# A change to a kernel

A Trainium2 kernel in Tile. Each change is traced through the code before it is run; then its result is given, and at the end why.

## The reference

~~~python
import numpy as np
import jax
import jax.numpy as jnp
def _softmax(x, axis=-1):
    return jax.nn.softmax(x, axis=axis)
def _gelu(x):
    return jax.nn.gelu(x, approximate=True)
def _silu(x):
    return jax.nn.silu(x)
def _sigmoid(x):
    return jax.nn.sigmoid(x)
def _layernorm(x, axis=-1, eps=1e-05):
    m = jnp.mean(x, axis=axis, keepdims=True)
    v = jnp.var(x, axis=axis, keepdims=True)
    return (x - m) / jnp.sqrt(v + eps)
def _scatter_add(tgt, idx, src, axis=0):
    return tgt.at[idx].add(src)
def _segment_sum(src, seg, n):
    return jax.ops.segment_sum(src, seg, n)
kernel_name = 'mk_pixart_seq_d1_seqx_r4_8f379d'
def setup_inputs(seed: int=0):
    np.random.seed(seed)
    _w = jnp.asarray
    def _rec_inputs():
        import jax
        import jax.numpy as jnp
        _rk = jax.random.key(seed)
        x = -0.0003929 + 0.9999 * jax.random.normal(jax.random.fold_in(_rk, 1), (8, 512, 256), jnp.float32)
        _lenS = 512 - jax.random.randint(jax.random.fold_in(_rk, 7), (8,), 0, max(1, 512 // 4) + 1, jnp.int32)
        _lenS2 = 64 - jax.random.randint(jax.random.fold_in(_rk, 8), (8,), 0, max(1, 64 // 4) + 1, jnp.int32)
        cond_1024 = 0.00782532 + 1.00527 * jax.random.normal(jax.random.fold_in(_rk, 11), (8, 256), jnp.float32)
        _ctx_1024P = jax.random.normal(jax.random.fold_in(_rk, 12), (8, 16, 256), jnp.float32)
        _ctx_1024c = jax.random.dirichlet(jax.random.fold_in(_rk, 512), 0.3 * jnp.ones((16,), jnp.float32), (8, 64))
        _ctx_1024t = jnp.einsum('bsk,bkd->bsd', _ctx_1024c, _ctx_1024P)
        _ctx_1024t = _ctx_1024t * jax.lax.rsqrt(jnp.mean(jnp.square(_ctx_1024t)) + 1e-12) * 0.953939
        ctx_1024 = -0.000761806 + 0.999296 * (_ctx_1024t + 0.3 * jax.random.normal(jax.random.fold_in(_rk, 612), (8, 64, 256), jnp.float32))
        return (x, cond_1024, ctx_1024)
    x, cond_1024, ctx_1024 = _rec_inputs()
    def _L0_xcond_setup():
        import jax, jax.numpy as jnp
        import numpy as np
        H = 256
        RH = 2 * H
        E = 3
        B, T, P = (8, 512, 64)
        LN_EPS = 1e-05
        def _layer_norm(x, gamma, beta):
            mu = jnp.mean(x, axis=-1, keepdims=True)
            var = jnp.mean(jnp.square(x - mu), axis=-1, keepdims=True)
            return (x - mu) * jax.lax.rsqrt(var + LN_EPS) * gamma + beta
        key = jax.random.key(seed)
        ks = jax.random.split(key, 24)
        s = lambda fan_in: 1.0 / np.sqrt(fan_in)
        inp = {'mix_hidden_states': jax.random.normal(ks[0], (B, T, H), jnp.float32), 'global_anchor': jax.random.normal(ks[1], (B, H), jnp.float32), 'prototype_bank': jax.random.normal(ks[2], (B, P, H), jnp.float32), 'ln_gamma': jnp.ones((H,), jnp.float32), 'ln_beta': jnp.zeros((H,), jnp.float32), 'Wq': jax.random.normal(ks[3], (H, H), jnp.float32) * s(H), 'Wk': jax.random.normal(ks[4], (H, H), jnp.float32) * s(H), 'Wv': jax.random.normal(ks[5], (H, H), jnp.float32) * s(H), 'router_W': jax.random.normal(ks[6], (3 * H, E), jnp.float32) * s(3 * H), 'router_b': jnp.zeros((E,), jnp.float32), 'e_w1': jax.random.normal(ks[7], (E, 3 * H, RH), jnp.float32) * s(3 * H), 'e_b1': jnp.zeros((E, RH), jnp.float32), 'e_w2': jax.random.normal(ks[8], (E, RH, H), jnp.float32) * s(RH), 'e_b2': jnp.zeros((E, H), jnp.float32), 'gate_w1': jax.random.normal(ks[9], (3 * H, H), jnp.float32) * s(3 * H), 'gate_b1': jnp.zeros((H,), jnp.float32), 'gate_w2': jax.random.normal(ks[10], (H, H), jnp.float32) * s(H), 'gate_b2': jnp.zeros((H,), jnp.float32), 'out_w': jax.random.normal(ks[11], (H, H), jnp.float32) * s(H), 'out_b': jnp.zeros((H,), jnp.float32)}
        return inp
    _L0_xcond_all = _L0_xcond_setup()
    _L0_xcond_in = {k: v for k, v in _L0_xcond_all.items() if k in ('ln_gamma', 'ln_beta', 'Wq', 'Wk', 'Wv', 'router_W', 'router_b', 'e_w1', 'e_b1', 'e_w2', 'e_b2', 'gate_w1', 'gate_b1', 'gate_w2', 'gate_b2', 'out_w', 'out_b')}
    del _L0_xcond_all
    return {'x': x, 'cond_1024': cond_1024, 'ctx_1024': ctx_1024, 'L0_xcond_ln_gamma': _L0_xcond_in['ln_gamma'], 'L0_xcond_ln_beta': _L0_xcond_in['ln_beta'], 'L0_xcond_Wq': _L0_xcond_in['Wq'], 'L0_xcond_Wk': _L0_xcond_in['Wk'], 'L0_xcond_Wv': _L0_xcond_in['Wv'], 'L0_xcond_router_W': _L0_xcond_in['router_W'], 'L0_xcond_router_b': _L0_xcond_in['router_b'], 'L0_xcond_e_w1': _L0_xcond_in['e_w1'], 'L0_xcond_e_b1': _L0_xcond_in['e_b1'], 'L0_xcond_e_w2': _L0_xcond_in['e_w2'], 'L0_xcond_e_b2': _L0_xcond_in['e_b2'], 'L0_xcond_gate_w1': _L0_xcond_in['gate_w1'], 'L0_xcond_gate_b1': _L0_xcond_in['gate_b1'], 'L0_xcond_gate_w2': _L0_xcond_in['gate_w2'], 'L0_xcond_gate_b2': _L0_xcond_in['gate_b2'], 'L0_xcond_out_w': _L0_xcond_in['out_w'], 'L0_xcond_out_b': _L0_xcond_in['out_b']}
def reference(x, cond_1024, ctx_1024, L0_xcond_ln_gamma, L0_xcond_ln_beta, L0_xcond_Wq, L0_xcond_Wk, L0_xcond_Wv, L0_xcond_router_W, L0_xcond_router_b, L0_xcond_e_w1, L0_xcond_e_b1, L0_xcond_e_w2, L0_xcond_e_b2, L0_xcond_gate_w1, L0_xcond_gate_b1, L0_xcond_gate_w2, L0_xcond_gate_b2, L0_xcond_out_w, L0_xcond_out_b):
    import jax
    import jax.numpy as jnp
    def _L0_xcond_ref(mix_hidden_states, global_anchor, prototype_bank, ln_gamma, ln_beta, Wq, Wk, Wv, router_W, router_b, e_w1, e_b1, e_w2, e_b2, gate_w1, gate_b1, gate_w2, gate_b2, out_w, out_b):
        import jax, jax.numpy as jnp
        import numpy as np
        H = 256
        RH = 2 * H
        E = 3
        B, T, P = (8, 512, 64)
        LN_EPS = 1e-05
        def _layer_norm(x, gamma, beta):
            mu = jnp.mean(x, axis=-1, keepdims=True)
            var = jnp.mean(jnp.square(x - mu), axis=-1, keepdims=True)
            return (x - mu) * jax.lax.rsqrt(var + LN_EPS) * gamma + beta
        x = mix_hidden_states
        nx = _layer_norm(x, ln_gamma, ln_beta)
        q = nx @ Wq
        k = prototype_bank @ Wk
        v = prototype_bank @ Wv
        scores = jnp.einsum('bth,bph->btp', q, k) * H ** (-0.5)
        weights = jax.nn.softmax(scores, axis=-1)
        evidence = jnp.einsum('btp,bph->bth', weights, v)
        anchor = jnp.broadcast_to(global_anchor[:, None, :], nx.shape)
        combined = jnp.concatenate([nx, evidence, anchor], axis=-1)
        router_logits = combined @ router_W + router_b
        router_probs = jax.nn.softmax(router_logits, axis=-1)
        h = jax.nn.silu(jnp.einsum('btc,ecr->bter', combined, e_w1) + e_b1)
        expert_out = jnp.einsum('bter,erh->bteh', h, e_w2) + e_b2
        routed = jnp.sum(expert_out * router_probs[..., None], axis=-2)
        g = jax.nn.sigmoid(jax.nn.silu(combined @ gate_w1 + gate_b1) @ gate_w2 + gate_b2)
        refined_delta = g * (routed @ out_w + out_b)
        return x + refined_delta
    x = _L0_xcond_ref(x, cond_1024, ctx_1024, L0_xcond_ln_gamma, L0_xcond_ln_beta, L0_xcond_Wq, L0_xcond_Wk, L0_xcond_Wv, L0_xcond_router_W, L0_xcond_router_b, L0_xcond_e_w1, L0_xcond_e_b1, L0_xcond_e_w2, L0_xcond_e_b2, L0_xcond_gate_w1, L0_xcond_gate_b1, L0_xcond_gate_w2, L0_xcond_gate_b2, L0_xcond_out_w, L0_xcond_out_b)
    return x
_drawn_inputs = setup_inputs
def setup_inputs(seed=0):
    import zlib
    import numpy as np
    out = dict(_drawn_inputs(seed))
    spreads = {'L0_xcond_ln_gamma': (1.0, 0.2),
     'L0_xcond_ln_beta': (0.0, 0.622),
     'L0_xcond_router_b': (0.0, 0.8),
     'L0_xcond_e_b1': (0.0, 0.41),
     'L0_xcond_e_b2': (0.0, 0.1),
     'L0_xcond_gate_b1': (0.0, 0.8),
     'L0_xcond_gate_b2': (0.0, 0.8),
     'L0_xcond_out_b': (0.0, 0.1)}
    factors = {}
    for name, (base, spread) in spreads.items():
        noise = np.random.default_rng([zlib.crc32(name.encode()), seed]).standard_normal(out[name].shape)
        drawn = base * np.exp(spread * noise) if base else spread * noise
        out[name] = jnp.asarray(drawn.astype(out[name].dtype))
    for name, factor in factors.items():
        out[name] = (out[name] * factor).astype(out[name].dtype)
    return out
~~~

## The kernel

This version passes the check below. Parts that the changes do not touch are left out, as marked.

~~~python
from contextlib import ExitStack
import concourse.bass as bass
import concourse.tile as tile
from concourse import mybir
from concourse.masks import make_identity
from concourse._compat import with_exitstack
F32 = mybir.dt.float32
AF = mybir.ActivationFunctionType
ALU = mybir.AluOpType
AX = mybir.AxisListType
PSUM = bass.MemoryType.PSUM
@with_exitstack
# ... lines 13 to 36 left out
):
    nc = tc.nc
    P = 128
    B, T, H = x.shape
    CT = context.shape[1]
    E, C3, RH = e_w1.shape
    KH = H // P
    NT = T // P
    RC = RH // P
    NE = E * RC
# ... lines 47 to 49 left out
    ED = E - 1
    NP = B // 2
    LN_EPS = 1e-5
    SCALE = float(H) ** -0.5
    const = ctx.enter_context(tc.tile_pool(name="const", bufs=1))
    dram = ctx.enter_context(tc.tile_pool(name="dram", bufs=2, space=bass.MemoryType.DRAM))
    setup = ctx.enter_context(tc.tile_pool(name="setup", bufs=2))
    xpool = ctx.enter_context(tc.tile_pool(name="xpool", bufs=2))
    npool = ctx.enter_context(tc.tile_pool(name="npool", bufs=2))
    work = ctx.enter_context(tc.tile_pool(name="work", bufs=2))
# ... lines 60 to 79 left out
    def gpsimd_behind(column):
        nc.gpsimd.tensor_copy(behind_t, column)
# ... lines 82 to 84 left out
    TB = 32
    NH = T // 2
    NJ = NH // TB
# ... lines 88 to 102 left out
    def load_x_blocks(b):
        S["xb", b] = xpool.tile([P, KH, T], F32, tag="xb", name=f"xb_{b}")
# ... lines 105 to 141 left out
    for src, n in (
        (e_b1.rearrange("e (c p) -> (e c) p", p=P), NE),
        (gate_b1.rearrange("(c p) -> c p", p=P), KH),
        (ln_gamma.rearrange("(c p) -> c p", p=P), KH),
        (ln_beta.rearrange("(c p) -> c p", p=P), KH),
        (gate_b2.rearrange("(c p) -> c p", p=P), KH),
# ... lines 148 to 168 left out
    S1, S2, S4 = range(3)
    def load_first(g, part):
        src, n = (e_w1[g], RH) if g < E else (gate_w1, H)
# ... lines 172 to 177 left out
    def load_anchor(g):
        src = e_w1[g] if g < E else gate_w1
        nc.sync.dma_start(wa[g], rows_of(src[anchor, :]))
    def combine(a, sums, add):
        (a11, a12), (a21, a22) = a
        s1, s2, s4 = sums
        add(s1, a21, a22, ALU.add)
        add(s2, s1, a11, ALU.subtract)
        add(a21, a11, a21, ALU.subtract)
        add(s4, a12, s2, ALU.subtract)
# ... lines 188 to 209 left out
    QB = 32
# ... lines 211 to 229 left out
        for _ in range(n):
# ... lines 231 to 298 left out
    def router_anchor():
# ... lines 300 to 309 left out
        dst = rrow.rearrange("e (i j) -> e j i", i=2)
        src = ps[:ED, :B].rearrange("e (j i) -> e j i", i=2)
        nc.scalar.activation(dst, src, AF.Identity, bias=rb_c[:, 0:1])
# ... lines 313 to 345 left out
    def turned(ps, rows_of_k, weights, first):
        for k in range(KH):
            w = weights[:, k, :].rearrange("p (c i f) -> p i c f", i=P // QB, f=QB)
            for i in range(P // QB):
                dst = ps[i * QB : (i + 1) * QB, first : first + weights.shape[2] // (P // QB)]
# ... lines 351 to 364 left out
        blocks = work.tile([P, KH, T], F32, tag="xg", name="ar_blocks", bufs=1)[:, 0, :]
# ... lines 366 to 379 left out
    w2o = const.tile([P, NE, H], F32, tag="w2o", name="w2o")
    w2s = const.tile([P, 3, NE // 2, P], F32, tag="w2s", name="w2s")
    HC = P // 2
    wsub = const.tile([P, 2, 3, E, HC], F32, tag="wsub", name="wsub")
# ... lines 384 to 390 left out
    def load_blocks(dst, src, halved=0):
        for k, plane in enumerate(dst):
            for i in range(P // TB):
                lo = k * P + i * TB
                n = NH if k * (P // TB) + i < halved else T
                for t in range(0, T, n):
                    nc.sync.dma_start(
                        plane[i * TB : (i + 1) * TB, t : t + n].rearrange("r (j c) -> r j c", c=TB),
                        src[t : t + n, lo : lo + TB].rearrange("(j r) c -> r j c", r=TB),
# ... lines 400 to 403 left out
    def load_second(e):
        if e + 1 < E:
            block = xpool.tile([P, KH, RH], F32, tag="xb", name=f"w2_{e}")
            w2[e] = [block[:, k, :] for k in range(KH)]
        else:
            block = wsub.rearrange("p a s e c -> p (a s e c)")
            w2[e] = [block[:, k * RH : (k + 1) * RH] for k in range(KH)]
        load_blocks(w2[e], e_w2[e])
    def transpose_second(u):
        e, i = u // 2, 2 * (u % 2)
        if u == 0:
            w2["T"] = [
                work.tile([P, T], F32, tag="r22", name="w2T_0", bufs=1),
                work.tile([P, 2, NJ, TB], F32, tag="w", name="w2T_1", bufs=1).rearrange(
# ... lines 418 to 420 left out
        for k in range(KH):
            nc.vector.transpose(
                w2["T"][u % 2][:, k * H : (k + 1) * H], w2[e][k][:, i * P : (i + 2) * P]
            )
    def second_layer(u):
        e, i = u // 2, 2 * (u % 2)
        ps = bank((4, 6, 7, 3)[u % 4], f"ps_w2o_{u}")
        for d in range(2):
            for k in range(KH):
                c = k * H + d * P
                nc.tensor.matmul(
                    ps[:, d * H : (d + 1) * H], w2["T"][u % 2][:, c : c + P], ow_sb[:, k, :],
                    start=(k == 0), stop=(k == KH - 1),
                )
        c = e * RC + i
        nc.scalar.copy(w2o[:, c : c + 2, :].rearrange("p c n -> p (c n)"), ps)
        if i:
# ... lines 438 to 481 stand in the diff
        (b11, b12), (b21, b22) = sub_blocks(j, p)
        t1, t2 = S["sub", j][p]
        return {
            1: (a11, b11), 2: (a12, b21), 3: (s4, b22), 4: (a22, b21),
            5: (s1, t1), 6: (s2, t2), 7: (a21, b12),
        }[n]
    def combine_second(e):
        a = w2o[:, e * RC : (e + 1) * RC, :].rearrange("p (q k) (i c) -> p q k i c", k=2, i=2)
        combine(
            [[a[:, :, k, i, :] for k in range(2)] for i in range(2)],
            [w2s[:, s, e * RC // 2 : (e + 1) * RC // 2, :] for s in (S1, S2, S4)],
            nc.gpsimd.tensor_tensor,
        )
    def second_bias():
        nc.vector.tensor_copy(b2o, ar["b2"].rearrange("p (i e) -> p i e", e=QB)[:, :, :E])
        for i in range(KH):
            nc.vector.tensor_scalar(
                b2o[:, i, 1:], b2o[:, i, 1:], b2o[:, i, 0:1], None, ALU.subtract
            )
        nc.vector.tensor_tensor(b2o[:, :, 0], b2o[:, :, 0], ob_c, ALU.add)
    S = {}
    def statistics(b, t0, t1):
        j, i = b // 2, b % 2
        if b % 2 == 0 and t0 == 0:
            S["mv", j] = work.tile([P, 2, NT, nc.vector.BN_AGGR_DIM], F32, tag="mv", name=f"mv_{j}")
            S["sd", j] = work.tile([P, 2, NT], F32, tag="sd", name=f"sd_{j}")
        for t in range(t0, t1):
            st = work.tile([P, nc.vector.BN_STATS_DIM], F32, tag="st", name=f"st_{b}_{t}")
# ... lines 510 to 513 left out
    def normalize(b, t0=0, t1=NT):
        mv, sd = (S[n, b // 2][:, b % 2] for n in ("mv", "sd"))
        if t0 == 0:
            S["rstd", b] = work.tile([P, NT], F32, tag="rstd", name=f"rstd_{b}")
# ... lines 518 to 520 left out
        for t in range(t0, t1):
            nc.vector.tensor_scalar(
                xn[:, t, :], x_sb[b][:, t, :], mv[:, t, 0:1], rstd[:, t : t + 1], ALU.subtract, ALU.mult
            )
        S["xn", b] = xn
    def scale_x(dst, k, src, vector):
        if vector:
            nc.vector.tensor_scalar(
                dst, src, gamma_c[:, k : k + 1], beta_c[:, k : k + 1], ALU.mult, ALU.add
# ... lines 530 to 573 left out
    def regroup_x(b):
        xg = work.tile([P, KH, T], F32, tag="xg", name=f"xg_{b}", bufs=1)
        load_blocks([xg[:, k, :] for k in range(KH)], S["xd", b // 2][b % 2])
        S["xg", b] = xg
    def transpose_blocks(b):
        xg = S.pop(("xg", b))
        nxT = npool.tile([P, KH, T], F32, tag="nxT", name=f"nxT_{b}")
        S["nxT", b] = nxT
        for k in range(KH):
            nc.vector.transpose(nxT[:, k, :], xg[:, k, :])
            scale_x(nxT[:, k, :], k, nxT[:, k, :], False)
    def combine_x(j, engine, ts=range(4)):
        b11, b21, b12, b22 = (S["nxT", 2 * j + i][:, k, :] for i in range(2) for k in range(KH))
        if 0 in ts:
            S["T", j] = work.tile([P, 3, T], F32, tag="T", name=f"T_{j}", bufs=1)
        t1, t2, t4 = (S["T", j][:, i, :] for i in range(3))
        t3 = b12
        for i, (dst, p, q) in enumerate(((t1, b12, b11), (t2, b22, t1), (t3, b22, b12), (t4, b21, t2))):
            if i in ts:
                engine.tensor_tensor(dst, p, q, ALU.subtract)
    def scores(j):
        ps = misc(f"ps_s_{j}")
        for g in range(2):
            for k in range(KH):
                for i, h in SIDES:
                    nc.tensor.matmul(
                        ps[side(i, h), g * NH : (g + 1) * NH],
                        mr[:, k, 2 * j + i, g * TB : (g + 1) * TB],
                        S["nxT", 2 * j + i][:, k, h * NH : (h + 1) * NH],
# ... lines 603 to 606 left out
    def exponents(j):
        ps = S.pop(("ps_s", j))
        w = work.tile([P, 2, NJ, TB], F32, tag="w", name=f"w_{j}", bufs=1)
        S["w", j] = w
        tokens = w.rearrange("p g j c -> p j g c")
        nc.vector.transpose(w.rearrange("p g j c -> p (g j c)"), ps)
        (nc.scalar.copy if j else nc.vector.tensor_copy)(logits(j)[:, 1, :], w[:, 0, :, 0])
        nc.vector.memset(w[:, 0, :, 0], 0.0)
        mx = work.tile([P, NJ], F32, tag="mx", name=f"mx_{j}")
        nc.vector.tensor_reduce(mx, tokens, AX.XY, ALU.max)
        sm = work.tile([P, NJ], F32, tag="sm", name=f"sm_{j}")
        S["sm", j] = sm
        if j == 0:
            nc.vector.tensor_tensor(w, w, by_token(mx), ALU.subtract)
            nc.scalar.activation(w, w, AF.Exp, scale=SCALE)
# ... lines 622 to 632 stand in the diff
        )
    def by_token(a):
        return a.unsqueeze(1).unsqueeze(3).to_broadcast([P, 2, NJ, TB])
    def softmax(j):
        w, sm = S["w", j], S.pop(("sm", j))
        rs = work.tile([P, NJ], F32, tag="rs", name=f"rs_{j}")
        nc.vector.reciprocal(rs, sm)
        nc.vector.tensor_tensor(w, w, by_token(rs), ALU.mult)
    def turn_weights(j):
        wT, w = work.tile([P, T], F32, tag="wT", name=f"wT_{j}", bufs=1), S["w", j]
        S["wT", j] = wT
        nc.vector.transpose(wT, w.rearrange("p g j c -> p (g j c)"))
        for i, h in SIDES:
            nc.vector.transpose(
                wT[side(i, 1 - h), h * NH : (h + 1) * NH],
                w[side(i, h), 1 - h, :, :].rearrange("p j c -> p (j c)"),
            )
    def evidence_logits(j):
        w, vr = S["w", j], S["vr", j]
        S["le", j] = le = work.tile([P, ED, NJ], F32, tag="le", name=f"le_{j}")
        for e in range(ED):
            pv = work.tile([P, 2, NJ, TB], F32, tag="pv", name=f"pv_{j}_{e}", bufs=1)
            nc.vector.tensor_tensor(
                pv, w, vr[:, e, :, :].unsqueeze(2).to_broadcast([P, 2, NJ, TB]), ALU.mult
# ... lines 657 to 660 left out
    def router_logits(j):
        lg, le = S["lg", j], S.pop(("le", j))
        nc.vector.tensor_tensor(
            lg[:, 1:, :], lg[:, 1:, :], rbias[:, j, :].unsqueeze(2).to_broadcast([P, ED, NJ]), ALU.add
        )
        nc.vector.tensor_tensor(lg[:, 1:, :], le, lg[:, 1:, :], ALU.add)
        mx = work.tile([P, NJ], F32, tag="rmx", name=f"rmx_{j}")
        nc.vector.tensor_reduce(mx, lg.rearrange("p e j -> p j e"), AX.X, ALU.max)
        nc.vector.tensor_tensor(
            lg, lg, mx.unsqueeze(1).to_broadcast([P, E, NJ]), ALU.subtract
        )
    def router_exp(j):
        S["ex", j] = work.tile([P, E, NJ], F32, tag="ex", name=f"ex_{j}")
        nc.scalar.activation(S["ex", j], S.pop(("lg", j)), AF.Exp)
    pr = const.tile([P, TB], F32, tag="pr", name="pr")
    nc.gpsimd.memset(pr, 0.0)
    def router(j):
        ex = S.pop(("ex", j))
        sm = work.tile([P, NJ], F32, tag="rsm", name=f"rsm_{j}")
# ... lines 680 to 686 left out
    def spread_probabilities(j):
# ... lines 688 to 696 left out
        rest = work.tile([P, 2, 2, ED, NH], F32, tag="pb", name=f"pb_{j}", bufs=1)
# ... lines 698 to 705 left out
    def probabilities(j, i, e):
        first, rest = S["pb", j]
        return rest[:, i, :, e - 1, :] if e else by_side(first[i])
    def by_side(flat):
        return flat.rearrange("p (h t) -> p h t", h=2)
    def value_weights(j, g, copy=nc.scalar.copy, whole=True):
        if ("vw", j) not in S and j > JS:
            S["vw", j] = w1[:, KH, :]
        elif ("vw", j) not in S:
            S["vw", j] = work.tile([P, R0 + ED], F32, tag="vw", name=f"vw_{j}", bufs=1)
        n0, n1 = (g * RH, (g + 1) * RH) if g < E else (G0, R0 + ED)
        vw = S["vw", j][:, n0:n1]
# ... lines 718 to 733 left out
    JS = NP - 2
    late_v = {}
    def block_rows(n):
# ... lines 737 to 739 left out
        if n is None:
            (a11, a12), (a21, a22) = v
            s1, s2, s4, s3 = free
# ... lines 743 to 767 left out
    def late_difference(part, n):
        ((b11, b12), (b21, b22)), ts = block_columns(part)
        t1, t2, t4 = (t.rearrange("p k b c -> p k (b c)") if len(t.shape) > 3 else t for t in ts)
        dst, p, m = ((t1, b12, b11), (t2, b22, t1), (b12, b22, b12), (t4, b21, t2))[n]
# ... lines 772 to 774 left out
    def late_product(part, n, ps, start=False):
        ((b11, b12), (b21, b22)), ts = block_columns(part)
        t1, t2, t4 = (t.rearrange("p k b c -> p k (b c)") if len(t.shape) > 3 else t for t in ts)
# ... lines 778 to 812 left out
    U, Z, Y = {}, {}, {}
# ... lines 814 to 816 left out
    def half_product(ps, lhsT, rhs, half, start, ts):
# ... lines 818 to 820 left out
        else:
# ... lines 822 to 826 left out
            group = f"half_{tag}_{finished[tag][1]}"
# ... lines 828 to 833 left out
    def read_bank(ps):
        last_half.pop(ps.name, None)
    def chunk(n, i, d):
# ... lines 837 to 839 left out
        return S["h", i, c // RC][:, c % RC, :]
    def silu(j, n, i, d, src=None):
        c = 2 * GROUPS[n] + d
        h = chunk(n, i, d)
        nc.scalar.activation(
            h, h if src is None else src, AF.Silu, bias=abias[:, c, 2 * j + i : 2 * j + i + 1]
        )
    def add(n, i, d, part):
        h = chunk(n, i, d)
        nc.vector.tensor_tensor(h, h, part, ALU.add)
    def keep_part(n, i, d, part):
        nc.scalar.copy(chunk(n, i, d), part)
    def hidden(j, q, k, i):
        return S["h", i, 2 * q // RC][:, (2 * q + k) % RC, :]
    def nx_factors(j, n, which):
        return nx_operands(j, n, which)[1:]
    def nx_operands(j, n, which):
        q = GROUPS[n]
        c = 2 * q
        A, Bx, T_ = S["nxT", 2 * j], S["nxT", 2 * j + 1], S["T", j]
        def a(k, d):
            return w1[:, k, (c + d) * P : (c + d + 1) * P]
        dst, lhsT, rhs = {
            1: (U, a(0, 0), A[:, 0, :]),
            2: (Y, a(1, 0), A[:, 1, :]),
            3: (Z, ws[:, S4, q, :], Bx[:, 1, :]),
            4: (U, a(1, 1), T_[:, 2, :]),
            5: (Z, ws[:, S1, q, :], T_[:, 0, :]),
            6: (U, ws[:, S2, q, :], T_[:, 1, :]),
            7: (U, a(0, 1), Bx[:, 0, :]),
        }[which]
# ... lines 871 to 876 stand in the diff
            b12 = hidden(j, q, 0, 1)
# ... lines 878 to 884 stand in the diff
            for step in steps.get(point, ()):
                step()
        for i in range(2):
            for k in range(KH):
                S["hg", i, k] = hpool.tile([P, T], F32, tag=f"hg{i}{k}", name=f"hg_{2 * j + i}_{k}")
        U[n], Z[n], Y[n] = (bank(i, f"ps_{u}_{j}_{n}") for i, u in ((0, "u"), (2, "z"), (3, "y")))
        nx_product(j, n, 1, True)
        keep_part(n, 0, 0, U[n])
        run(1)
        nx_product(j, n, 5, True)
# ... lines 895 to 906 left out
    SLOTS = (
        "Y.0 W.0 | vw",
# ... lines 909 to 919 left out
        "P6.2 P6.1 | g2 g3",
# ... lines 921 to 923 left out
        "Y.3 P6.2 | k11.1 nm1.2 nm1.3 xd1 xb0 xg xb1",
        "P7.1 P2.1 | w00.2 k10.2 lg0.0",
        "P5.3 P2.3 | a10.2",
        "P6.3 P7.1 | a00.1 s10.2 a00.3 k11.3",
        "P7.2 V.1 | a11.1 s00.1",
        "P1.4 P6.3 | w10.2 s00.3 w00.1",
        "Y.4 P7.2 | s11.1 w00.3 k10.3",
        "P1.6 P1.4 | a11.2",
# ... lines 932 to 965 left out
    LATE = (
# ... lines 967 to 970 left out
    HOME = {
# ... lines 972 to 1089 left out
    def half_layers(j):
        slots, late, home = (SLOTS, LATE, HOME) if j else (SLOTS_0, LATE_0, HOME_0)
        W = {}
        banks_of = {"U": U, "V": Z, "Y": Y, "Z": Z, "W": W}
        def target(kind, n):
            role = kind[0] if kind[0] != "P" else nx_role(kind)
            dst = banks_of[role]
# ... lines 1097 to 1104 left out
        def half(token, k):
            kind, n = token.split(".")
            n = int(n)
            dst, start = target(kind, n)
# ... lines 1109 to 1205 left out
    TOP, BOTTOM = row_half(0), row_half(1)
    LOW, HIGH = slice(0, NH), slice(NH, T)
# ... lines 1208 to 1223 left out
    def inner_weights(steps):
        wide, narrow = S["wi"]
        add = nc.vector.tensor_tensor
        for p, step in steps:
            a11, a12, a21, a22 = inner_factors(p)
            s1, s4 = wide[TOP, p - 2], wide[BOTTOM, p - 2]
            s2 = narrow[TOP if p == 2 else BOTTOM]
# ... lines 1231 to 1251 left out
    def inner_x(j, steps):
        x2, x3 = (S["nxT", 2 * j + i][:, 1, :] if ("nxT", 2 * j + i) in S else None for i in range(2))
        c1, c2, c3 = S["in"]
        sub = lambda dst, p, q: nc.vector.tensor_tensor(dst, p, q, ALU.subtract)
# ... lines 1256 to 1271 left out
    def inner_product(j, p, m, n):
        x = S["nxT", 2 * j + p - 2][:, 1, :]
        c1, c2, c3 = S["in"]
# ... lines 1275 to 1288 left out
    def last_half_layers(j):
# ... lines 1290 to 1347 left out
        def step(token):
# ... lines 1349 to 1358 left out
            if kind[:2] in ("cA", "ms", "va", "vb"):
# ... lines 1360 to 1365 left out
                elif kind[1] == "a":
                    nc.vector.tensor_tensor(h[:, 1, :], read(key)[:, LOW], h[:, 5, :], ALU.add)
                else:
                    u3 = read(key)[:, LOW].unsqueeze(1).to_broadcast([P, 2, NH])
                    nc.vector.tensor_tensor(h[:, 4:6, :], u3, h[:, 4:6, :], ALU.add)
# ... lines 1371 to 1384 left out
            elif kind[0] == "a":
                role = {"a00": "Y", "a11": "U", "a10": "Z"}[kind]
                add(n, int(kind[1]), int(kind[2]), read(f"{role}.{n}"))
            else:
                i, d = int(kind[1]), int(kind[2])
                src = {"s01": "U"}.get(kind) if not n else {"s00": "Y", "s10": "X", "s01": "U"}.get(kind)
                silu(j, n, i, d, None if src is None else read(f"{src}.{n}"))
        for e in range(E):
            for i in range(2):
                S["h", i, e] = h_tile(i, e, f"h_{2 * j + i}_{e}")
        for token in ORDER_3.split():
            step(token)
        S["late", j] = [lambda t=tokens: [step(x) for x in t.split()] for tokens in LATE_3]
    gate_sums = {}
    def gate_differences(j, steps=range(4)):
        (b11, b12), (b21, b22) = [[S["hg", i, k] for i in range(2)] for k in range(2)]
        if 0 in steps:
            gate_sums[j] = [
                work.tile([P, T], F32, tag=tag, name=f"g_{name}_{j}", bufs=n)
                for name, tag, n in (("t2", "r21", 1), ("t3", "yb", 2), ("t4", "yb", 2))
            ]
        t2, t3, t4 = gate_sums[j]
        todo = ((b12, b12, b11), (t2, b22, b12), (t3, t2, b11), (t4, b21, t2))
        for n in steps:
            dst, p, m = todo[n]
            nc.vector.tensor_tensor(dst, p, m, ALU.subtract)
    SUB_BANKS = ((0, 2, 7), (6, 7, 2), (0, 2, 4))
    def outputs(j, steps):
# ... lines 1413 to 1420 stand in the diff
        hg = [[S["hg", i, k] for i in range(2)] for k in range(2)]
        (b11, b12), (b21, b22) = hg
        gw = [[gw2_sb[:, k, i * P : (i + 1) * P] for k in range(2)] for i in range(2)]
        def scratch_x(tag):
            return work.tile([P, T], F32, tag=tag, name=f"g_{tag}_{j}", bufs=1)
        def gate(k, i, src, part=None):
            if part is not None:
# ... lines 1428 to 1437 stand in the diff
        product(u, gw[0][0], b11, start=True)
        product(z, gw2s[:, S1, :], b12, start=True)
        finish, finish_silu, weigh_last = S.pop(("late", j))
        finish()
        nc.scalar.copy(g1, u)
        nc.scalar.copy(g22, z)
        run("first")
        spares(6, 7, 4)
        product(y, gw[0][1], b21, start=True)
        product(u, gw2s[:, S2, :], t2)
        nc.scalar.copy(g2, u)
        finish_silu()
        gate(0, 0, g1, y)
        run("second")
        product(z, gw2s[:, S4, :], b22)
        gate(0, 1, g2, z)
        run("third")
        run("values")
        product(u, gw[1][0], t3)
# ... lines 1457 to 1462 stand in the diff
            return w2o[:, 2 * q + k, i * P : (i + 1) * P]
        def experts(ps, lhs, k, i, start=False):
            for q in range(NQ):
# ... lines 1466 to 1474 stand in the diff
                )
                nc.vector.tensor_tensor(d, p, m, ALU.subtract)
        def bias_sum(role, i, row):
            r = work.tile([P, T], F32, tag=role, name=f"{role}_{j}", bufs=1)
            nc.scalar.activation(
                by_side(r), probabilities(j, row, 1), AF.Identity, bias=b2o[:, i, 0:1],
                scale=b2o[:, i, 1:2],
            )
            for e in range(2, E):
                nc.vector.scalar_tensor_tensor(
                    by_side(r), probabilities(j, row, e), b2o[:, i, e : e + 1], by_side(r), ALU.mult, ALU.add
                )
            return r
        def keep(r, ps):
            nc.vector.tensor_tensor(r, r, ps, ALU.add)
        def store(yb, i, row, ts, queues):
            rows_out = out[2 * j + row, ts, :].rearrange("(j r) c -> r j c", r=TB)
            for m in range(P // TB):
                lo = i * P + m * TB
                queues[m % len(queues)].dma_start(
                    rows_out[:, :, lo : lo + TB],
# ... lines 1496 to 1508 stand in the diff
            yb = work.tile([P, T], F32, tag="yb", name=f"yb_{2 * j + row}_{i}")
            nc.vector.transpose(yb, xb)
            nc.vector.tensor_tensor(r, r, S["hg", row, i], ALU.mult)
            nc.vector.tensor_tensor(r, r, yb, ALU.add)
        def gated(ps, i, row, ts):
            g = S["hg", row, i][:, ts]
            nc.vector.tensor_tensor(g, ps, g, ALU.mult)
            return g
        def finish_late(r, ps, i, row):
            g = gated(ps, i, row, slice(0, T))
# ... lines 1519 to 1528 stand in the diff
                (3, 5): fifth[BOTTOM, HIGH],
                **{(2, n): chains[2][BOTTOM, LOW] for n in (1, 6, 7)},
                **{(3, n): chains[3][TOP, LOW] for n in (1, 6, 7)},
            }
            fresh = {(2, 1), (3, 1), (2, 2), (2, 3), (2, 4), (2, 5), (3, 5)}
            def pair(*which):
                todo = [(home[w], *sub_operands(j, *w), w in fresh) for w in which]
                for e in range(E):
                    for ps, lhs, rhs, first in todo:
                        product(ps, lhs[:, e, :], rhs[e], start=first and e == 0)
            def both(dst):
# ... lines 1540 to 1570 stand in the diff
            bias_sum(f"r{i + 1}{row + 1}", i, row) for i, row in ((0, 0), (1, 1), (0, 1), (1, 0))
        )
        ug = u
        u, y, z = (bank(i, f"ps_{n}2_{j}") for i, n in ((1, "u"), (3, "y"), (5, "z")))
        experts(u, lambda q: a(q, 0, 0), 0, 0, start=True)
        product(ug, gw[1][1], t4)
        gate(1, 0, ug)
        keep(r11, u)
        run("P1")
        experts(z, combo(S1), 0, 1, start=True)
        subtract((0, 1), ((1, 1), (0, 1)))
        keep(r22, z)
        run("P8")
# ... lines 1584 to 1609 stand in the diff
            run("P4")
            return
        def turn_rest(r):
            rest = work.tile([P, 2, NT, P], F32, tag="xg", name="rest", bufs=1)
            for n, part in enumerate((S["hg", 0, 0], r)):
                pt = misc(f"pt_rest_{n}")
                for t in range(NT):
                    ts = slice(t * P, (t + 1) * P)
                    nc.tensor.transpose(pt[:, ts], part[:, ts], ident)
                nc.scalar.copy(rest[:, n, :, :].rearrange("p t c -> p (t c)"), pt)
            return rest
        def token_experts(ps, t):
            for q in range(NQ):
                product(ps, hidden(j, q, 1, 0)[:, t * P : (t + 1) * P], a(q, 0, 1), start=q == 0)
        def finish_rows(y, rest, ps, t, queue):
            nc.vector.tensor_tensor(y, ps, rest[:, 0, t, :], ALU.mult)
            nc.vector.tensor_tensor(y, y, rest[:, 1, t, :], ALU.add)
            queue.dma_start(out[2 * j, t * P : (t + 1) * P, :P], y)
        subtract((0, 1), ((1, 0), (0, 1)))
        experts(z, combo(S4), 1, 1)
        finish_early(r11, 0, 0)
        finish_early(r21, 1, 0)
        finish(r12, z, 0, 1)
        experts(u, lambda q: a(q, 1, 0), 0, 0)
        finish(r22, u, 1, 1)
        rest = turn_rest(r11)
        experts(u, lambda q: a(q, 1, 1), 0, 1)
        tokens = [bank(b, f"ps_tokens_{b}")[:, :P] for b in (2, 0, 5, 3)]
        for t in range(NT):
            token_experts(tokens[t], t)
        finish_late(r21, u, 1, 0)
        y = work.tile([P, NT, P], F32, tag="yb", name="y_rows")
        for t in range(NT):
            finish_rows(y[:, t, :], rest, tokens[t], t, nc.sync if t % 2 else nc.scalar)
    with tc.manual_schedule(engines=None):
        ctx_rows = context.flatten_outer_dims().rearrange("(t p) d -> p t d", p=P)
        for d in range(2):
            half = slice(d * NX // 2, (d + 1) * NX // 2)
# ... lines 1648 to 1650 left out
        for dst, src in late_rows:
            nc.scalar.dma_start(dst, src)
# ... lines 1653 to 1728 left out
        late = []
        for j in range(NP):
            within, between = {}, {}
            def put(where, n, step, *args):
                where.setdefault(n, []).append(lambda: step(*args))
            spares(7, 5)
            if j == 0:
                spares(4, 5, 1)
                copies = []
                def value_product(g):
                    value_weights(0, g, lambda *args: copies.append(args), False)
                def copy_values():
                    nc.scalar.copy(*copies.pop(0))
# ... lines 1742 to 1751 left out
            elif j < JS:
                put(within, 3, value_weights, j, 1, nc.scalar.copy, False)
            elif j == JS:
# ... lines 1755 to 1759 left out
            if j + 1 < NP:
                b0, b1 = 2 * j + 2, 2 * j + 3
                if j + 2 < NP:
                    put(between, "P3", load_x, b0 + 2)
                    put(between, "P3", load_x, b1 + 2)
                else:
                    put(between, "first", inner_weights, ((3, 1), (2, 1), (2, 2), (2, 4)))
                    put(between, "second", inner_weights, ((3, 2), (2, 3)))
                    put(between, "third", inner_weights, ((3, 3), (3, 4)))
                    put(between, "P1", inner_x, j + 1, ("x1",))
                put(between, "begin", transpose_blocks, b0)
                put(between, "gate", regroup_x, b1)
                put(between, "values", value_weights, j + 1, E)
                put(between, "begin", store_router_rows, j + 1)
                put(between, "begin", spread_router_rows, j + 1)
# ... lines 1775 to 1782 stand in the diff
                if j + 1 == JS:
                    put(between, "P6", lambda: late.append(late[2]()))
                put(between, "P6", exponents, j + 1)
                if j + 1 == JS:
# ... lines 1787 to 1793 stand in the diff
                    def late_start():
                        late[:] = late_values(0, (0, 2, 4))
                    put(between, "P1", late_start)
                    put(between, "P5", lambda: late[0]())
                put(between, "P7", softmax, j + 1)
                if j + 1 < JS:
# ... lines 1800 to 1807 stand in the diff
            (half_layers if j + 1 < NP else last_half_layers)(j)
            outputs(j, between)
_INS = ["x", "cond_1024", "ctx_1024"] + [
    "L0_xcond_" + n
    for n in (
        "ln_gamma", "ln_beta", "Wq", "Wk", "Wv", "router_W", "router_b", "e_w1", "e_b1", "e_w2",
        "e_b2", "gate_w1", "gate_b1", "gate_w2", "gate_b2", "out_w", "out_b",
    )
]
_OUTS = [((8, 512, 256), "float32")]
def kernel(**inputs):
# ... lines 1819 to 1825 left out
    for name in _INS:
        a = _np.ascontiguousarray(inputs[name])
        arrays[f"in_{name}_dram"] = a
        args.append(nc.dram_tensor(f"in_{name}_dram", a.shape, _mybir.dt.from_np(a.dtype), kind="ExternalInput").ap())
    for i, (shape, dtype) in enumerate(_OUTS):
        dt = _mybir.dt.from_np(_np.dtype(dtype))
        args.append(nc.dram_tensor(f"out_{i}_dram", shape, dt, kind="ExternalOutput").ap())
# ... lines 1833 to 1837 left out
~~~

## The check

Each version is built for the chip and then run in the instruction-level simulator with its race detector on. The run must end, and the outputs must be finite and agree with the reference within bounds. A version can fail by a data race, a semaphore race, a deadlock, NaN or inf, wrong values, a read of memory that it has not written, or a refusal by the build. The simulator fills memory that was never written with NaN and refuses most reads of bytes that still belong to an earlier tile. Tile gives a tile its slot at its first write; tiles of one tag take their slots in the order in which the code first writes them, while other ready work may be reordered; a deadlock over slots is found when the kernel is built.

## Change 1, to the kernel above

~~~diff
--- before.py
+++ after.py
@@ -438,44 +438,55 @@
             combine_second(e)
         if u == 2 * E - 1:
             for p in (2, 3):
-                combine(sub_weights(p), sub_sums(p), nc.gpsimd.tensor_tensor)
+                combine_sub(p)
+    def combine_sub(p):
+        (a11, a12), (a21, a22) = sub_weights(p)
+        s1, s2, s4 = sub_sums(p)
+        add = nc.gpsimd.tensor_tensor
+        add(s1, a21, a22, ALU.add)
+        add(s2, s1, a11, ALU.subtract)
+        add(a21, a21, a11, ALU.subtract)
+        add(s4, s2, a12, ALU.subtract)
+        for a in (s2, a11):
+            nc.gpsimd.tensor_scalar_mul(a, a, -1.0)
+    def restore_sub(p):
+        (a11, _), (a21, _) = sub_weights(p)
+        nc.gpsimd.tensor_scalar_mul(a11, a11, -1.0)
+        nc.gpsimd.tensor_tensor(a21, a21, a11, ALU.add)
     def sub_weights(p):
         if p == 3:
             w = w2s[:, S4].rearrange("p (e v) c -> p v e c", v=2)
         else:
-            w = w2o[:, 1::2, (p == 4) * P : (p == 4) * P + P].rearrange("p (e v) c -> p v e c", v=2)
+            w = w2o[:, 1::2, :P].rearrange("p (e v) c -> p v e c", v=2)
         return [[w[:, v, :, i * HC : (i + 1) * HC] for v in range(2)] for i in range(2)]
     def sub_sums(p):
-        return [wsub[:, p == 3, s] for s in (S1, S2, S4)]
+        return [wsub[:, p - 2, s] for s in (S1, S2, S4)]
     def sub_blocks(j, p):
-        k, i = {2: (1, 0), 3: (1, 1), 4: (0, 1)}[p]
+        i = p - 2
         return [
-            [[S["h", i, e][:, 2 * v + k, t * NH : (t + 1) * NH] for e in range(E)] for t in range(2)]
+            [[S["h", i, e][:, 2 * v + 1, t * NH : (t + 1) * NH] for e in range(E)] for t in range(2)]
             for v in range(2)
         ]
     def sub_temps(j):
+        chunks = [S["T", j][:, c // 2, c % 2 * NH : (c % 2 + 1) * NH] for c in range(2 * E)]
         if j == JS:
+            chunks += [S["vw", j][:, c * NH : (c + 1) * NH] for c in range(2 * E)]
             rest = late_v[0][1][2]
-            chunks = [S["vw", j][:, c * NH : (c + 1) * NH] for c in range(7)]
         else:
             tiles = [xpool.tile([P, NT, H], F32, tag="x", name=f"sub_{j}_{n}") for n in range(2)]
-            chunks = [t[:, c, :] for t in tiles for c in range(NT)]
-            rest = None
-        assert NH == H
-        if rest is not None:
-            chunks.append(rest[:, :NH])
-        S["sub", j] = {3: [chunks[:E], chunks[E : 2 * E]]}
-        return chunks[2 * E :]
-    def more_temps(j, chunks):
-        last = work.tile([P, KH, T], F32, tag="xg", name=f"sub_{j}", bufs=1).rearrange("p k t -> p (k t)")
-        chunks = chunks + [last[:, c * NH : (c + 1) * NH] for c in range(4)]
-        S["sub", j][2] = chunks[:E], chunks[E : 2 * E]
+            chunks += [tiles[c // NT][:, c % NT, :] for c in range(2 * E)]
+            rest = tiles[1].rearrange("p t h -> p (t h)")[:, T:]
+        S["sub", j] = {p: [chunks[c : c + E] for c in (2 * E * n, 2 * E * n + E)] for n, p in enumerate((3, 2))}
+        S["sub rest", j] = rest
     def sub_step(j, p, n):
         (b11, b12), (b21, b22) = sub_blocks(j, p)
         t1, t2 = S["sub", j][p]
-        dst, a, b = {1: (t1, b12, b11), 2: (t2, b22, t1), 3: (b12, b22, b12), 4: (b21, b21, t2)}[n]
+        dst, src = {0: (t1, b12), 1: (t1, b11), 5: (t2, b22), 2: (t2, t1), 3: (b12, b22), 4: (b21, t2)}[n]
         for e in range(E):
-            nc.gpsimd.tensor_tensor(dst[e], a[e], b[e], ALU.subtract)
+            if n in (0, 5):
+                nc.sync.dma_start(dst[e], src[e])
+            else:
+                nc.gpsimd.dma_start(dst[e], src[e], accum_op=ALU.add)
     def sub_operands(j, p, n):
         (a11, a12), (a21, a22) = sub_weights(p)
         s1, s2, s4 = sub_sums(p)
@@ -622,11 +633,12 @@
             return
         nmx = work.tile([P, NJ], F32, tag="nmx", name=f"nmx_{j}")
         nc.vector.tensor_scalar_mul(nmx, mx, -SCALE)
-        for t in range(NJ):
+        def exponent(t):
             nc.scalar.activation(
                 w[:, :, t, :], w[:, :, t, :], AF.Exp, bias=nmx[:, t : t + 1], scale=SCALE,
                 accum_out=sm[:, t : t + 1],
             )
+        S["exps"] = [lambda t=t: exponent(t) for t in range(NJ)]
     def sum_weights(j):
         nc.vector.tensor_reduce(
             S["sm", j], S["w", j].rearrange("p g j c -> p j g c"), AX.XY, ALU.add
@@ -871,6 +883,8 @@
         return dst.get(n), lhsT, rhs
     def nx_product(j, n, which, start=False):
         product(*nx_operands(j, n, which), start=start)
+    def turned_signs(j, k):
+        return k == 1 and j < NP - 1
     def weigh_chunk(j, m, i, d):
         q = GROUPS[m]
         if d is None:
@@ -878,7 +892,15 @@
             nc.vector.tensor_tensor(b12, b12, hidden(j, q, 0, 0), ALU.subtract)
         else:
             h = by_side(hidden(j, q, d, i))
-            nc.vector.tensor_tensor(h, h, probabilities(j, i, 2 * q // RC), ALU.mult)
+            p = probabilities(j, i, 2 * q // RC)
+            if not turned_signs(j, d):
+                nc.vector.tensor_tensor(h, h, p, ALU.mult)
+                return
+            for t in range(2):
+                if t == q % 2:
+                    nc.vector.scalar_tensor_tensor(h[:, t, :], h[:, t, :], -1.0, p[:, t, :], ALU.mult, ALU.mult)
+                else:
+                    nc.vector.tensor_tensor(h[:, t, :], h[:, t, :], p[:, t, :], ALU.mult)
     def gate_layer(j, steps):
         n = 0
         def run(point):
@@ -1413,8 +1435,11 @@
         last = j == NP - 1
         if last:
             for p in (2, 3):
-                (a11, _), (a21, _) = sub_weights(p)
-                nc.gpsimd.tensor_tensor(a21, a11, a21, ALU.subtract)
+                restore_sub(p)
+        else:
+            sub_temps(j)
+            for n in (0, 5, 1, 2):
+                sub_step(j, 3, n)
         def run(point):
             for step in steps.get(point, ()):
                 step()
@@ -1428,10 +1453,6 @@
                 nc.vector.tensor_tensor(hg[k][i], src, part, ALU.add)
                 src = hg[k][i]
             nc.scalar.activation(hg[k][i], src, AF.Sigmoid, bias=gb2_c[:, k : k + 1])
-        if not last:
-            chunks = sub_temps(j)
-            for n in (1, 2):
-                sub_step(j, 3, n)
         t2, t3, t4 = gate_sums.pop(j)
         g1, g2, g22 = scratch_x("r11"), scratch_x("r12"), scratch_x("r22")
         u, z, y = (bank(i, f"ps_g{n}_{j}") for n, i in (("u", 0), ("z", 2), ("y", 4)))
@@ -1457,6 +1478,9 @@
         gate(1, 1, g22, u)
         run("begin")
         weigh_last()
+        if not last:
+            for n in (0, 5, 1, 2):
+                sub_step(j, 2, n)
         run("gate")
         NQ = NE // 2
         def a(q, i, k):
@@ -1466,9 +1490,20 @@
                 product(ps, lhs(q), hidden(j, q, k, i), start=start and q == 0)
         def combo(s):
             return lambda q: w2s[:, s, q, :]
-        def subtract(dst, other):
+        def subtract(dst, other, es=range(E)):
             (k, i), (k2, i2), (k3, i3) = dst, *other
-            for e in range(E):
+            for e in es:
+                if turned_signs(j, k2):
+                    d, p, m = (
+                        [
+                            S["h", ii, e].rearrange("p c (h t) -> p (c h) t", h=2)[:, at, :]
+                            for at in (slice(2 * kk + 1, 2 * kk + 5, 3), slice(2 * kk, 2 * kk + 6, 5))
+                        ]
+                        for kk, ii in ((k, i), (k2, i2), (k3, i3))
+                    )
+                    nc.vector.tensor_tensor(d[0], p[0], m[0], ALU.subtract)
+                    nc.vector.scalar_tensor_tensor(d[1], p[1], -1.0, m[1], ALU.mult, ALU.subtract)
+                    continue
                 d, p, m = (
                     S["h", ii, e].rearrange("p (q k) t -> p q k t", k=2)[:, :, kk, :]
                     for kk, ii in ((k, i), (k2, i2), (k3, i3))
@@ -1496,13 +1531,11 @@
                     yb[m * TB : (m + 1) * TB, ts].rearrange("r (j c) -> r j c", c=TB),
                 )
         def finish(r, ps, i, row):
+            yb = work.tile([P, T], F32, tag="yb", name=f"yb_{2 * j + row}_{i}")
             nc.vector.tensor_tensor(r, r, ps, ALU.add)
-            finish_sum(r, i, row)
-        def finish_sum(r, i, row):
-            yb = work.tile([P, T], F32, tag="yb", name=f"yb_{2 * j + row}_{i}")
             nc.vector.tensor_tensor(r, r, S["hg", row, i], ALU.mult)
             nc.vector.transpose(yb, r)
-            nc.gpsimd.tensor_tensor(yb, yb, S["xb", 2 * j + row][:, i, :], ALU.add)
+            nc.gpsimd.dma_start(yb, S["xb", 2 * j + row][:, i, :], accum_op=ALU.add)
             store(yb, i, row, slice(0, T), (nc.sync,))
         def finish_early(r, i, row):
             xb = S["xb", 2 * j + row][:, i, :]
@@ -1519,10 +1552,11 @@
             nc.vector.tensor_tensor(r, r, g, ALU.add)
             nc.vector.transpose(g, r)
             store(g, i, row, slice(0, T), (nc.scalar, nc.sync))
-        def split_products(r2, r3, y, z):
+        def split_products(r2, r3, u2, y, z):
             chains = {p: bank(b, f"ps_sub{p}_{j}") for p, b in zip((2, 3), SUB_BANKS[j])}
             fifth = bank(SUB_BANKS[j][2], f"ps_sub5_{j}")
-            g2, g3, rest = (hidden(j, q, 0, 0) for q in range(3))
+            tile_ = work.tile([P, KH, T], F32, tag="xg", name=f"sub_g_{j}", bufs=1)
+            g2, g3, rest = tile_[:, 0, :], tile_[:, 1, :], S["sub rest", j]
             home = {
                 (2, 2): y[TOP, LOW], (2, 3): y[TOP, HIGH], (2, 4): y[BOTTOM, LOW], (2, 5): y[BOTTOM, HIGH],
                 (3, 2): z[TOP, LOW], (3, 3): z[TOP, HIGH], (3, 4): z[BOTTOM, LOW],
@@ -1540,31 +1574,40 @@
                 return dst.rearrange("p (h t) -> p h t", h=2)
             def twice(src):
                 return src.unsqueeze(1).to_broadcast([HC, 2, NH])
-            u2, u3 = home[2, 1], home[3, 1]
+            c2, c3 = home[2, 1], home[3, 1]
             add = nc.vector.tensor_tensor
+            def exponent(n):
+                for _ in range(n):
+                    S["exps"].pop(0)()
+            exponent(1)
             pair((2, 5), (2, 2))
             nc.scalar.copy(rest[TOP, LOW], home[2, 5])
             sub_step(j, 2, 4)
+            exponent(2)
             pair((2, 1), (3, 2))
-            nc.scalar.copy(g2[TOP, LOW], u2)
+            nc.scalar.copy(g2[TOP, LOW], c2)
             sub_step(j, 3, 4)
-            finish_sum(r22, 1, 1)
+            exponent(2)
             pair((3, 5), (3, 1))
-            nc.scalar.copy(g3[TOP, LOW], u3)
+            nc.scalar.copy(g3[TOP, LOW], c3)
+            exponent(1)
+            keep(r3, u2)
             pair((2, 6), (2, 3))
-            nc.scalar.copy(g2[TOP, HIGH], u2)
+            nc.scalar.copy(g2[TOP, HIGH], c2)
+            exponent(1)
             nc.scalar.copy(rest[BOTTOM, HIGH], home[3, 5])
             nc.scalar.copy(rest[TOP, HIGH], home[3, 5])
             add(r2[TOP, HIGH], r2[TOP, HIGH], rest[TOP, LOW], ALU.add)
-            pair((2, 4), (3, 6))
-            nc.scalar.copy(g3[TOP, HIGH], u3)
+            pair((2, 7), (3, 6))
+            nc.scalar.copy(g3[TOP, HIGH], c3)
+            exponent(1)
             add(r3[:, HIGH], r3[:, HIGH], rest[:, HIGH], ALU.add)
-            add(r2, r2, y, ALU.add)
-            pair((2, 7), (3, 3))
-            nc.scalar.copy(both(g2[BOTTOM, :]), twice(u2))
+            nc.scalar.copy(both(g2[BOTTOM, :]), twice(c2))
+            pair((2, 4), (3, 3))
+            add(r2, r2, g2, ALU.add)
             pair((3, 4), (3, 7))
-            nc.scalar.copy(both(g3[BOTTOM, :]), twice(u3))
-            finish(r2, g2, 0, 0)
+            nc.scalar.copy(both(g3[BOTTOM, :]), twice(c3))
+            finish(r2, y, 0, 0)
             add(r3, r3, z, ALU.add)
             finish(r3, g3, 0, 1)
         r11, r22, r12, r21 = (
@@ -1584,26 +1627,24 @@
         subtract((0, 0), ((0, 1), (0, 0)))
         run("P5")
         if not last:
-            more_temps(j, chunks)
-            for n in (1, 2):
-                sub_step(j, 2, n)
             sub_step(j, 3, 3)
         experts(u, combo(S2), 0, 1)
         if last:
             keep(r12, u)
+            gpsimd_behind(r12[:, 0:1])
         else:
             u2 = work.tile([P, T], F32, tag="yb", name=f"u2_{j}")
             nc.scalar.copy(u2, u)
-        gpsimd_behind((r12 if last else u2)[:, 0:1])
+            subtract((0, 1), ((1, 0), (0, 1)), (0,))
         run("P6")
         if not last:
-            subtract((0, 1), ((1, 0), (0, 1)))
+            subtract((0, 1), ((1, 0), (0, 1)), (1, 2))
             sub_step(j, 2, 3)
+        if not last:
+            split_products(r11, r12, u2, y, z)
             experts(u, lambda q: a(q, 1, 0), 0, 0)
-            keep(r22, u)
+            finish(r22, u, 1, 1)
             run("P7")
-            keep(r12, u2)
-            split_products(r11, r12, y, z)
             run("P3")
             experts(u, lambda q: a(q, 1, 1), 0, 1)
             finish(r21, u, 1, 0)
@@ -1775,8 +1816,7 @@
                 put(between, "P8", transpose_blocks, b1)
                 if j == JS:
                     put(between, "P8", inner_x, j + 1, ("x4",))
-                    put(between, "P5", inner_x, j + 1, ("d1", "d2", "d3", "d4"))
-                    put(between, "P6", inner_x, j + 1, ("x2", "x3"))
+                    put(between, "P5", inner_x, j + 1, ("d1", "d2", "d3", "d4", "x2", "x3"))
                 if j + 1 == JS:
                     put(between, "P6", lambda: late[1]())
                 put(between, "P6", scores, j + 1)
@@ -1787,7 +1827,8 @@
                     put(between, "P6", lambda: late.pop()())
                     for n in range(4):
                         put(between, "P6", late_difference, 1, n)
-                put(between, "P6", combine_x, j + 1, nc.gpsimd)
+                    put(between, "P6", lambda: late[3]())
+                put(between, "P7", combine_x, j + 1, nc.gpsimd)
                 if j + 1 < JS:
                     put(between, "P6", value_weights, j + 1, 2)
                 elif j + 1 == JS:
@@ -1800,8 +1841,6 @@
                     put(between, "P7", value_weights, j + 1, 0)
                 put(between, "P7", evidence_logits, j + 1)
                 put(between, "P7", router_logits, j + 1)
-                if j + 1 == JS:
-                    put(between, "P7", lambda: late[3]())
                 put(between, "P3", turn_weights, j + 1)
                 put(between, "P3", router_exp, j + 1)
             gate_layer(j, within)
~~~

### Trace

1. The diff, in order.
   - `combine_sub`/`restore_sub` replace `combine` on `sub_weights` (w2o odd chunks `:P`, and w2s S4).
   - `sub_blocks` fixes k=1 with i=p-2.
   - `sub_temps` takes T_j, then vw or two "x" tiles, plus a "sub rest". `more_temps` goes.
   - `sub_step` becomes sync copies and gpsimd accumulating DMAs.
   - `exponents` defers its activations into `S["exps"]`.
   - `turned_signs` negates halves in `weigh_chunk` and `subtract`.
   - The `sub_step` calls move, and `finish` adds x by DMA.
   - `split_products` gets u2, an "xg" tile, a new pair order, and a place before P7.
   - `inner_x` x2/x3, `late[3]` and `combine_x` move between points.

2. Signs of the data. In `weigh_chunk`, `t == q % 2` is negated for k=1, and q=2e+v, so v = q%2. `sub_blocks` gives rows v and columns t. So b11 = -B11, b22 = -B22, and b12, b21 keep their sign. With additions only: t1 = b12+b11 = B12-B11, as before. t2 = b22+t1 = -(B22-t1). Step 3 gives b12 = B12-B22, the negative of the old. Step 4 gives b21 = B21+t2' = B21-t2, as before.

3. Signs of the weights. `add(a21, a21, a11, ALU.subtract)` is the negative of the old a21 and meets the negated b12. `add(s4, s2, a12, ...)` is the negated s4 and meets -B22. s2 and a11 are then multiplied by -1, meeting the negated t2 and -B11. s1, a12 and a22 meet unnegated data. All seven products are unchanged. s4 reads s2 before its negation, and a21 reads a11 before its own.

4. Does the last pair see sound weights? `restore_sub` negates a11 back and then adds it to a21 = A21-A11, which yields A21. `turned_signs` is false at j=NP-1. In j<NP-1, `combo(S4)` and `a(q,0,1)` are not used by the printed `experts` calls. `a(q,1,0)` and `a(q,1,1)` lie in columns P:, outside `:P`.

5. Who else reads negated hidden chunks? `subtract` with k2=1. Flattened (c h) positions for kk=1: `slice(3, 7, 3)` is 3, 6 (v0 t1, v1 t0: positive), and `slice(2, 8, 5)` is 2, 7 (v0 t0, v1 t1: negated). For kk=0 they are 1, 4 and 0, 5, the same (v,t). The second op computes p*(-1)-m, the wanted difference. Shapes are [P,2,256] on all operands. `subtract((0,0), ((0,1),(0,0)))` has k2=0 and takes the old path.

6. Order of the in-place steps. `sub_step(j,3,3)` changes hidden(1,1) after `subtract((0,1), ((1,1),(0,1)))`. `sub_step(j,2,3)` changes hidden(1,0) after both parts, es (0,) and (1, 2). `pair((2,5),(2,2))` precedes `sub_step(j,2,4)`, and (3,2) precedes `sub_step(j,3,4)`. Steps 0, 5, 1, 2 write only temps. For p=3 they stand where the old calls stood as far as emission goes, since only function definitions and assignments that emit nothing lie between. For p=2 they follow `weigh_last()`, so hidden(1,0) is weighted.

7. Accumulating DMAs. The Trainium skill's DMA page puts accumulate on SWDGE only, and says an accumulate loses writes that land between its read and write, so the earlier DMA's semaphore must be waited for. Issue is `nc.gpsimd.dma_start(..., accum_op=ALU.add)`, fp32 SBUF to SBUF, 128 partitions, no cast. The sync copy to t1 and the later add to t1 overlap on a tile, as do t1's add and t2's read of it. Tile tracks those accesses and generates the waits, even though queue order would not suffice. No destination names an element twice.

8. Temps. T_j is [P,3,512], six 256-wide chunks: c//2 up to 2, in range; they serve p=3. Could T_j still be needed? Products 4, 5, 6 read T_ in the half layers. `finish()` of the late list is called after the p=3 temps are written. Its tokens are left out. The printed code after it reads u, z and then frees spares 6, 7, 4, which fits evacuation rather than further products, but does not prove it. This remains open.

9. T's single slot: `combine_x(j+1)` writes T_{j+1} and now stands at P7. `split_products` with its last T_j read is emitted before `run("P7")`, so the slot frees in time. `scores(j+1)` at P6 still precedes the in-place b12 change.

10. p=2 temps: for j<JS, tile 0 whole and tile 1 rows 0, 1; rest is `[:, T:]` of 1024, so 512 wide. "x" first writes are sub_0, sub_1, then `load_x` at P3, after the split. For JS, six vw chunks reach 1536, below the old 1792. rest is `late_v[0][1][2]`, formerly cut to `:NH`, now indexed up to HIGH (512). Its definition is left out, so its width is not established.

11. "xg" (one slot): xg_b1 is read at P8 by `transpose_blocks`; sub_g is first written in the split, later. "yb" (two slots): u2, then yb of r2, then yb of r3. The third needs u2 or the yb of r2 dead, and `keep(r3, u2)` precedes it. No cycle appears.

12. `S["exps"]`: NJ = 256/32 = 8. Pops are 1+2+2+1+1+1 = 8. `exponents(j+1)` at P6 fills it for j+1 = 1..3, each before the split; `softmax` at P7 reads sm after all eight. j=0 returns earlier and is never popped.

13. PSUM in the split. Chain 2 runs 1, 6, 7, copied after each; the order (2,7) before (2,4) leaves (2,4) on y[BOTTOM,LOW], whose `start` clears bits in y's bottom quadrants but keeps the finished (2,5) data. The PSUM page says `first_mm` clears bits, not data. g2 is complete before `add(r2, r2, g2, ...)`, and `finish(r2, y, 0, 0)` adds P2, P3, P4, P5 after (2,4). Chain 3 likewise: (3,7) before the copy to g3 BOTTOM.

14. u (bank 1) holds the S2 sum; `experts(u, a(q,1,0))` now continues after the split. SUB_BANKS use 0, 2, 4, 6, 7, with y in 3 and z in 5, so no `first_mm` printed there touches bank 1. `finish(r22, u, 1, 1)` replaces keep plus `finish_sum` with the same sum.

15. Moves at JS: x2/x3 go to P5 but still precede `scores`, in the old relative order after d4. Their buffers are in left-out lines. `late[3]` still follows `late_difference`.

16. Weighing: the algebra, tag orders and pop counts close. The riskiest new access is the accumulating DMA into t1 and t2 over T_j, closed for ordering by Tile's waits on tracked overlaps. What stays open rests on unprinted lines: whether the late tokens still read T_j, and the width of the JS rest. The printed lines show no fault, so a pass is forecast.

Verdict before the run: it passes the check (chance of passing: 77 in 100).

### Result

The version passed the check.

## Why change 1 passed

A near version gave wrong values:

~~~text
output 0 (8, 512, 256): relative error 1.911e-01 (under 2e-2 is asked for); farthest at (3, 313, 49): 4.124693870544434 for -0.8188291788101196
~~~

From that version to this one (the hunks that bear on the fault; 5 others are left out):

~~~diff
--- before.py
+++ after.py
@@ -445,8 +445,9 @@
         add = nc.gpsimd.tensor_tensor
         add(s1, a21, a22, ALU.add)
-        add(s2, a11, s1, ALU.subtract)
+        add(s2, s1, a11, ALU.subtract)
         add(a21, a21, a11, ALU.subtract)
         add(s4, s2, a12, ALU.subtract)
-        nc.gpsimd.tensor_scalar_mul(a11, a11, -1.0)
+        for a in (s2, a11):
+            nc.gpsimd.tensor_scalar_mul(a, a, -1.0)
     def restore_sub(p):
         (a11, _), (a21, _) = sub_weights(p)
~~~

The product signs are the easiest place to break. The new accumulating DMAs use `accum_op=ALU.add`, so `weigh_chunk` negates b11 and b22, and three weights must be negated to match: `a21`, `s4` and `s2`, with `a11` also flipped. The old `combine` gave s4 = a12 - s2. Product 3 pairs `s4` with `b22`, now -B22, so `s4` must become s2 - a12 with the positive s2 = s1 - a11. The passing code orders it so: `add(s2, s1, a11, ALU.subtract)`, `add(s4, s2, a12, ALU.subtract)`, and only then the loop `for a in (s2, a11)` negates.

The near version wrote `add(s2, a11, s1, ALU.subtract)`, so s2 was already negative when `s4` read it. Then `s4` = -(s1 - a11) - a12, wrong in one term; `s2` and `a11` came out right. Only product 3 is wrong.

The message fits. Batch 3 is j=1, row 1, and column 49 lies in the first 128 columns that `finish(r3, g3, 0, 1)` stores. Product 3 goes to `z[TOP, HIGH]`: token 313 lies in HIGH (256 to 511), and column 49 likely in TOP, whose definition `row_half` is left out. The rule is the code's algebra. Five other hunks differ and are not printed here; no run isolates them, but the printed lines alone make product 3 wrong.

On a chip. No chip run of this version is shown, and a pass in the simulator leaves that open.

The trace in hindsight. Steps 2 and 3 decided it: the signs of all seven products, and "s4 reads s2 before its negation", which is exactly what the near version breaks.

Step 9's "in-place b12 change" is the one that `combine_x` makes in `nxT` through `t3 = b12`, now at P7. `scores` reads that block at P6, before it, so the step holds.

Recounted and right: positions 3, 6, 2, 7; eight pops; 1536 and 1792; the 512-wide rest.

Steps 8, 10 and 15 rested on left-out lines. The pass settles that neither T_j's late readers nor the width of the JS rest fails the check.

To carry over. When subtractions are turned into add-only accumulations by flipping signs, recompute each combined weight from the values present at its line, and check that each read of a negated intermediate stands before or after its flip, as the reader's formula needs.
